# A change to a kernel

A Trainium2 kernel in raw Bass. Each change is traced through the code before it is run; then its result is given, and at the end why.

## The inputs

From the reference program:

~~~python
kernel_name = 'mk_flamingo_gated_d2_seqx_r8_8509d0'
~~~

The reference program's inputs, by name, type and shape:

~~~text
x: float32 [4, 512, 128]
ctx_1024: float32 [4, 77, 128]
itok_BxS_8_8191: int32 [4, 512]
itok_BxS2_1_8191: int32 [4, 77]
mask_BxSxS2_if1: int32 [4, 512, 77]
g_xattn: float32 [2]
g_ffn: float32 [2]
L0_xattn_Wq: float32 [128, 128]
L0_xattn_Wk: float32 [128, 128]
L0_xattn_Wv: float32 [128, 128]
L0_xattn_Wo: float32 [128, 128]
L0_xattn_bo: float32 [128]
L0_ffn_w_router: float32 [128, 8]
L0_ffn_w1: float32 [8, 128, 512]
L0_ffn_b1: float32 [8, 512]
L0_ffn_w2: float32 [8, 512, 128]
L0_ffn_b2: float32 [8, 128]
L1_xattn_W_q: float32 [128, 128]
L1_xattn_W_k: float32 [128, 128]
L1_xattn_W_v: float32 [128, 128]
L1_xattn_W_o: float32 [128, 128]
L1_ffn_gate_w: float32 [8, 128]
L1_ffn_w1: float32 [512, 8, 128]
L1_ffn_b1: float32 [8, 512]
L1_ffn_w2: float32 [128, 8, 512]
L1_ffn_b2: float32 [8, 128]
~~~

## The kernel

This version passes the check below. Parts that the changes do not touch are left out, as marked.

~~~python
from contextlib import ExitStack
import numpy as np
import concourse.bass as bass
from concourse import mybir
F32, F32R, BF16 = mybir.dt.float32, mybir.dt.float32r, mybir.dt.bfloat16
I32, U32 = mybir.dt.int32, mybir.dt.uint32
ALU, ACT, AX = mybir.AluOpType, mybir.ActivationFunctionType, mybir.AxisListType
B, Q, KV, D, H, HD = 4, 512, 77, 128, 16, 8
E, F, TOPK = 8, 512, 2
P = 128
LAYERS = 2
NT = B * Q // P
TPB = Q // P
G = 4
JH = H // G
GK = JH * KV
PW = GK + 1
NC3 = 3
CH = PW // NC3
FC = F // P
BW = FC + D
SLOTS = B * Q * TOPK // P + E - 1
# ... lines 23 to 33 left out
C_P = C_TK + PAIRS
C_HM = C_P + 1
# ... lines 36 to 43 left out
def constant_table():
# ... lines 45 to 54 left out
    for j in range(JH):
        c[:96, C_HM + j] = (p[:96] % 32) // HD == j
    ratio = 2.0 ** (-8.0 / H)
    slope = np.array([ratio ** i for i in range(1, H + 1)], np.float32)
    high = (((slope.view(np.uint32) + 0x800) >> 12) << 12).astype(np.uint32).view(np.float32)
    for r, part in ((2, high), (3, slope - high), (4, high), (5, slope - high)):
        c[96 + r, C_NEG:C_NEG + H] = -part
# ... lines 62 to 64 left out
    c[:H, C_SL] = slope
    for layer in range(LAYERS):
        for n in range(NC3):
            for i in range(CH):
                r = n * CH + i
                at = C_BD + (layer * NC3 + n) * 32
                if r < GK:
                    c[i, at + HD * (r // KV):at + HD * (r // KV) + HD] = 1.0
# ... lines 73 to 79 left out
def build(nc, x, ctxT, attnw, bo, gates, posq, posk, mask, router, w1, w2, b1, b2, consts, out):
    ctx = ExitStack()
    with ctx:
        def sb(name, shape, dt=F32):
            return ctx.enter_context(nc.sbuf_tensor(name, shape, dt))
        made = {}
        def sem(name):
            if name not in made:
                made[name] = ctx.enter_context(nc.semaphore(name))
# ... lines 89 to 100 stand in the diff
        rden = sb("rden", [P, 256])
        pos = sb("pos", [P, B * Q], F32R)
        maskb = sb("maskb", [P, NT, KV], BF16)
        nanrow = sb("nanrow", [P, NT])
        W1 = sb("W1", [P, E * F])
        W2 = sb("W2", [P, E * FC * D])
        BB = sb("BB", [P, E * BW])
        scratch = sb("scratch", [P, 4004])
        tgbo = sb("tgbo", [P, D])
# ... lines 110 to 114 left out
        stat = sb("stat", [P, TPB, 6])
        mv = sb("mv", [P, TPB, 2])
        rstd = sb("rstd", [P, 3, TPB])
        mx = sb("mx", [P, 2, 8])
        arenaA = sb("arenaA", [P, 6144])
        arenaB = sb("arenaB", [P, 4216])
        PT = arenaA[0:CH, :].rearrange("p (u m q) -> p u m q", u=2, m=G * NC3)
        Dm = arenaB[:, 0:2 * 2 * GK].rearrange("p (n g k) -> p n g k", n=2, g=2)
        Pr = arenaB[:, 4 * GK:4 * GK + 2 * G * PW].rearrange("p (u g k) -> p u g k", u=2, g=G)
        OT = arenaB[:, 3704:4216].rearrange("p (u q) -> p u q", u=2)
        GX = arenaA[:, 0:RING * D].rearrange("p (n d) -> p n d", n=RING)
        W1s = arenaA[:, RING * D:RING * D + 4 * F].rearrange("p (n f) -> p n f", n=4)
# ... lines 127 to 130 left out
        cmp1 = arenaA[:, 0:1024].rearrange("p (t e f) -> p t e f", t=NT, e=E)
        cmp2 = arenaA[:, 1024:2048].rearrange("p (t e f) -> p t e f", t=NT, e=E)
        ohlo = arenaA[:, 2048:4096].bitcast(BF16).rearrange("p (n c) -> p n c", n=PAIRS)
        ohhi = arenaA[:, 4096:4096 + PAIRS * SLOTS // 2].bitcast(BF16).rearrange("p (n c) -> p n c", n=PAIRS)
        ohpt = arenaA[:, 4736:4736 + PAIRS * SLOTS].bitcast(BF16).rearrange("p (n c) -> p n c", n=PAIRS)
        Yin = arenaA[:, 0:4096].rearrange("p (k t d) -> p k t d", k=TOPK, t=NT)
        posi = W1[96:128, 0:2048].bitcast(I32)
        posf = W1[96:128, 2048:4096]
# ... lines 139 to 147 stand in the diff
        kpf = scratch[0:H, 1848:1848 + B * KV]
# ... lines 149 to 155 stand in the diff
        slot = ql32[:, 384:416].rearrange("p (t k) -> p t k", k=TOPK)
        slotb = ql32[:, 416:480].rearrange("p (a n) -> p a n", a=2)
# ... lines 158 to 177 stand in the diff
            return (SLOTS - j + 3) // 4
        ident = cst[:, C_ID:C_ID + P]
        x_v = x.rearrange("(t p) d -> p t d", p=P)
        out_v = out.rearrange("(t p) d -> p t d", p=P)
        block = ctx.enter_context(nc.Block())
        @block.sync
        def _(sp):
            sp.dma_start(scratch[:, 1232:1232 + B * KV], ctxT).then_inc(sem("ctx_in"), 16)
            sp.dma_start(aw[:, 0], attnw[:, 0]).then_inc(sem("aw_in0"), 16)
            for b in range(B):
                sp.dma_start(X[:, TPB * b:TPB * b + TPB, :], x_v[:, TPB * b:TPB * b + TPB, :])\
                  .then_inc(sem(f"x_in{b}"), 16)
# ... lines 190 to 201 stand in the diff
                for j in range(JH):
                    k = 0
                    while k < KV:
                        n, r = divmod(KV * j + k, CH)
                        m = min(CH - r, KV - k)
                        src = Vs[l][k:k + m, :].rearrange("k (b g j d) -> k (b g) j d", b=B, g=G, j=JH)
# ... lines 208 to 233 stand in the diff
            for h in range(H):
                g, j = divmod(h, JH)
                for r, src in enumerate((kph, kpl)):
                    dst = kaug[96 + r:97 + r, 1, B * g:B * g + B, j, :].bitcast(F32)
                    sp.dma_start(dst, src[h:h + 1, :].bitcast(F32).rearrange("p (b k) -> p b k", b=B))\
                      .then_inc(sem("kbias_in"), 16)
            def expert_weights(l):
                sp.dma_start(W1[:, :], w1[l]).then_inc(sem(f"ew_in{l}"), 16)
                sp.dma_start(W2[:, :], w2[l]).then_inc(sem(f"ew_in{l}"), 16)
                biases = BB[:, :].rearrange("p (e c) -> p e c", c=BW)
# ... lines 244 to 264 stand in the diff
                for b in range(B):
                    for k in range(TOPK):
                        sp.dma_start(Yin[:, k, TPB * b:TPB * b + TPB, :], yv[:, k, TPB * b:TPB * b + TPB, :])\
# ... lines 268 to 274 stand in the diff
                  .then_inc(sem("out_done"), 16)
            sp.wait_ge(sem("out_done"), 16 * B)
        @block.gpsimd
        def _(pool):
            chain = [0]
            def link(ins):
                chain[0] += 1
                ins.then_inc(sem("pool_chain"), 1)
                pool.wait_ge(sem("pool_chain"), chain[0])
            def apart(name, count):
                pool.wait_ge(sem(name), count)
            pool.memset(vbd[:, :, :, :, :], 0.0).then_inc(sem("vbd_zero"), 1)
            pool.memset(onesb[:, :], 1.0).then_inc(sem("ones_ready"), 1)
            pool.memset(Pr[:, :, :, GK:PW], 1.0).then_inc(sem("pad_ready0"), 1)
            pool.wait_ge(sem("cst_in"), 16)
            pool.tensor_copy(identb[:, :], ident).then_inc(sem("identb_ready"), 1)
            pool.tensor_copy(trib[:, :], cst[:, C_TRI:C_TRI + P]).then_inc(sem("trib_ready"), 1)
            def biased(b):
                pool.wait_ge(sem("xn_ready0"), b + 1)
                pool.tensor_tensor(X[:, TPB * b:TPB * b + TPB, :], X[:, TPB * b:TPB * b + TPB, :],
                                   tgbo[:, :].unsqueeze(1).to_broadcast([P, TPB, D]), ALU.add)\
                    .then_inc(sem("xb_ready0"), 1)
                apart("xb_ready0", b + 1)
            pool.wait_ge(sem("tg_ready"), 1)
            pool.wait_ge(sem("bo_in"), 16)
            link(pool.tensor_scalar(tgbo[:, :], tgbo[:, :], tg[:, 0:1], None, ALU.mult))
            biased(0)
            biased(1)
            neg = cst[96:128, C_NEG:C_NEG + H].rearrange("p (g j) -> p g j", g=G)
            kc = kaug[96:128, 1, :, :, :].rearrange("p (g b) j k -> p g b j k", g=G)
            for g in range(G):
                pool.tensor_copy(kc[:, g], neg[:, g, :].unsqueeze(1).unsqueeze(3).to_broadcast([32, B, JH, KV]))\
                    .then_inc(sem("kconst_ready"), 1)
                apart("kconst_ready", g + 1)
            pool.wait_ge(sem("kpos_in"), 16)
            link(pool.tensor_copy(kpf, kpi))
            link(pool.tensor_scalar(kpf, kpf, cst[0:H, C_SL:C_SL + 1], None, ALU.mult))
# ... lines 312 to 324 stand in the diff
            link(pool.tensor_tensor(posf, posf, posh.bitcast(F32), ALU.subtract))
            link(pool.tensor_scalar(posf, posf, cst[96:128, C_QA + 1:C_QA + 2],
                                    cst[96:128, C_QA + 2:C_QA + 3], ALU.mult, ALU.add))
            link(pool.tensor_scalar(posh, posh.bitcast(F32), cst[96:128, C_QA:C_QA + 1], None, ALU.mult))
            pool.tensor_tensor(pos[96:128, :], posh.bitcast(F32), posf, ALU.add).then_inc(sem("pos_ready"), 1)
            apart("pos_ready", 1)
            pool.wait_ge(sem("mask_in"), 16)
            link(pool.tensor_scalar(mcnt, mski, 0.0, None, ALU.is_equal))
# ... lines 333 to 339 stand in the diff
                    pool.wait_ge(sem("y_ready0"), SLOTS)
                    for j in range(4):
                        pool.wait_ge(sem(f"scat{j}"), 16 * scatters_of(j))
                    pool.memset(Pr[:, :, :, GK:PW], 1.0).then_inc(sem("pad_ready1"), 1)
                    apart("pad_ready1", 1)
                    for b in range(B):
                        pool.wait_ge(sem("xn_ready1"), b + 1)
                        pool.wait_ge(sem("mask_ready"), 1)
                        pool.tensor_tensor(X[:, TPB * b:TPB * b + TPB, :], X[:, TPB * b:TPB * b + TPB, :],
                                           nanrow[:, TPB * b:TPB * b + TPB].unsqueeze(2).to_broadcast([P, TPB, D]),
# ... lines 350 to 357 left out
                pool.wait_ge(sem(f"resid{l}"), B * 2)
                for s in range(RING):
                    gather(s)
                for s in range(SLOTS):
                    if s + RING < SLOTS:
# ... lines 363 to 365 left out
                    pool.indirect_dma_start(yd[l], bass.IndirectOffsetOnAxis(ap=sidx[:, s:s + 1], axis=0),
                                            Yb[:, s % 4, :], None, bounds_check=TOPK * B * Q - 1,
                                            oob_is_err=False).then_inc(sem(f"scat{s % 4}"), 16)
        @block.scalar
        def _(act):
            act.dma_start(cst[:, :], consts).then_inc(sem("cst_in"), 16)
            act.dma_start(gt[:, :], gates.to_broadcast([P, 4])).then_inc(sem("gt_in"), 16)
# ... lines 373 to 403 stand in the diff
                        n = 2 * t + hf
                        act.wait_ge(sem(f"sub{l}"), n + 1)
                        if t >= 2:
# ... lines 407 to 419 stand in the diff
                        dst = PT[:, v % 2, NC3 * g:NC3 * g + NC3, P * (t % 2):P * (t % 2) + P]
                        act.activation(dst, bank(4 + m % 2)[0:CH, 0:NC3 * P].rearrange("p (c q) -> p c q", c=NC3),
# ... lines 422 to 427 stand in the diff
                    if b >= 2:
                        act.wait_ge(sem(f"lg_ps{l}"), b - 1)
                    act.activation(xnT[:, b % 2, :], bank(b), ACT.Copy).then_inc(sem(f"xmt_ready{l}"), 1)
                act.wait_ge(sem(f"lsub{l}"), 1)
                act.activation(ex, tmpE, ACT.Exp).then_inc(sem(f"lexp{l}"), 1)
            def experts(l):
# ... lines 434 to 439 left out
                def w1_copy(s, c):
# ... lines 441 to 443 left out
                    act.activation(W1s[:, c % 4, :], W1[:, bass.ds(e, F)], ACT.Copy)\
# ... lines 445 to 457 left out
                for s in range(SLOTS - TAIL, SLOTS):
                    gelu(s, s)
            for l in range(LAYERS):
                attention(l)
                routing(l)
                experts(l)
        @block.tensor
# ... lines 465 to 500 stand in the diff
                    if n >= 2:
                        pe.wait_ge(sem(f"sub{l}"), n - 1)
                    for g in (2 * hf, 2 * hf + 1):
                        at = P * (t % TPB)
                        rhs = kaug[0:K, l, B * g + b, :, :].rearrange("p j k -> p (j k)")
                        last = pe.matmul(bank(g)[:, 0:GK], qaug[0:K, b % 2, g, at:at + P], rhs,
                                         start=True, stop=(l == 0))
                        if l:
                            last = pe.matmul(bank(g)[:, 0:GK].rearrange("p (j k) -> p j k", j=JH), identb[:, :],
                                             maskb[:, t, :].unsqueeze(1).to_broadcast([P, JH, KV]),
                                             start=False, stop=True)
                    last.then_inc(sem(f"s_ps{l}"), 1)
            def turn(l, t):
                for g in range(G):
                    m = G * t + g
                    if g % 2 == 0:
                        pe.wait_ge(sem(f"exp{l}"), 2 * t + g // 2 + 1)
# ... lines 518 to 521 left out
                    for c in range(NC3):
                        last = pe.transpose(bank(4 + m % 2)[0:CH, P * c:P * c + P],
                                            Pr[:, t % 2, g, CH * c:CH * c + CH], ident)
                    last.then_inc(sem(f"pt_ps{l}"), 1)
            def values(l, v):
                b = v // 2
                pe.wait_ge(sem(f"pt_ready{l}"), 2 * G * (v + 1))
# ... lines 529 to 532 left out
                for den in range(2):
                    for c in range(NC3):
                        for g in range(G):
                            at = C_BD + (l * NC3 + c) * 32
                            lhs = cst[0:CH, at:at + 32] if den else vbd[:, l, c, G * b + g, :]
                            last = pe.matmul(bank(6)[32 * g:32 * g + 32, 256 * den:256 * den + 256], lhs,
                                             PT[:, v % 2, NC3 * g + c, :], start=(c == 0), stop=(c == NC3 - 1))
# ... lines 540 to 572 stand in the diff
                        values(l, t // 2)
                out_product(l, NT // 2 - 1)
            def routing(l):
                for b in range(B):
                    pe.wait_ge(sem(f"xm_ready{l}"), b + 1)
                    for i in range(TPB):
                        last = pe.transpose(bank(b)[:, P * i:P * i + P], XM[:, TPB * b + i, :], ident)
                    last.then_inc(sem(f"xmt_ps{l}"), 1)
                if l == 0:
                    pe.wait_ge(sem("rw_in"), 16)
                pe.wait_ge(sem(f"resid{l}"), 2 * B)
                for b in range(B):
                    pe.wait_ge(sem(f"xmt_ready{l}"), b + 1)
                    for i in range(TPB):
                        t = TPB * b + i
                        last = pe.matmul(bank(7)[:, E * t:E * t + E], xnT[:, b % 2, P * i:P * i + P],
                                         rw[:, l, :], start=True, stop=True)
                    last.then_inc(sem(f"lg_ps{l}"), 1)
# ... lines 591 to 594 left out
                place = bank(6)[:, 0:(NT + 1) * E]
                pe.matmul(place[:, 0:NT * E], trib[:, :], Ab[:, :, :].rearrange("p t e -> p (t e)"),
                          start=True, stop=False, skip_group_check=True)
                for t in range(NT):
                    n = NT - t
                    last = pe.matmul(place[:, E * (t + 1):].rearrange("p (t e) -> p t e", e=E), onesb[:, :],
                                     Ab[:, t, :].unsqueeze(1).to_broadcast([P, n, E]),
                                     start=False, stop=(t == NT - 1), skip_group_check=True)
                last.then_inc(sem(f"place_ps{l}"), 1)
                pe.wait_ge(sem(f"onehot{l}"), 1)
                for n in range(PAIRS):
                    last = pe.matmul(bank(5)[:, 0:2 * SLOTS], ohlo[:, n, :], ohpt[:, n, :],
                                     start=(n == 0), stop=(n == PAIRS - 1))
                last.then_inc(sem(f"inv_ps{l}"), 1)
            def experts(l):
# ... lines 610 to 614 left out
                def x_turn(s, c, i):
# ... lines 616 to 618 left out
                    pe.transpose(bank(c % 2)[:, 0:P], GX[:, c % RING, :], ident).then_inc(sem(f"xT_ps{l}"), 1)
                def up(s, c):
# ... lines 621 to 624 left out
                    for n in range(FC):
                        last = pe.matmul(bank(2 + c % 2)[:, P * n:P * n + P], W1s[:, c % 4, P * n:P * n + P],
                                         XT[:, c % 2, :], start=True, stop=True)
                    last.then_inc(sem(f"h_ps{l}"), 1)
                def down(s, c):
# ... lines 630 to 632 left out
                    for n in range(FC):
                        last = pe.matmul(bank(6 + c % 2)[:, 0:D], ge[:, c % 4, P * n:P * n + P],
                                         W2[:, bass.ds(at[c] + n * D, D)], start=(n == 0), stop=(n == FC - 1))
                    last.then_inc(sem(f"yt_ps{l}"), 1)
# ... lines 637 to 649 left out
                    steps(i, HEAD, RING)
                for s in range(SLOTS - TAIL, SLOTS):
                    load_expert(s, s)
                    if s + 2 < SLOTS:
# ... lines 654 to 659 stand in the diff
        @block.vector
        def _(dve):
            chain = [0]
            def link(ins):
                chain[0] += 1
                ins.then_inc(sem("dve_chain"), 1)
                dve.wait_ge(sem("dve_chain"), chain[0])
            def normalise(src, dst):
                for i in range(TPB):
                    last = dve.bn_stats(stat[:, i, :], src[:, i, :])
                link(last)
                for i in range(TPB):
                    last = dve.bn_aggr(mv[:, i, :], stat[:, i, :])
                link(last)
                y, yi, var, t = rstd[:, 0, :], rstd[:, 0, :].bitcast(I32), rstd[:, 1, :], rstd[:, 2, :]
                link(dve.tensor_scalar(var, mv[:, :, 1], LN_EPS, None, ALU.add))
                link(dve.tensor_scalar(yi, var.bitcast(I32), 1, None, ALU.logical_shift_right))
                link(dve.tensor_scalar(yi, yi, -1.0, float(0x5F3759DF), ALU.mult, ALU.add))
                for _ in range(3):
                    link(dve.tensor_tensor(t, y, y, ALU.mult))
                    link(dve.tensor_tensor(t, t, var, ALU.mult))
                    link(dve.tensor_scalar(t, t, -0.5, 1.5, ALU.mult, ALU.add))
                    link(dve.tensor_tensor(y, y, t, ALU.mult))
                for i in range(TPB):
                    last = dve.tensor_scalar(dst[:, i, :], src[:, i, :], mv[:, i, 0:1], y[:, i:i + 1],
                                             ALU.subtract, ALU.mult)
                return last
            def batch_tiles(t, b):
                return t[:, TPB * b:TPB * b + TPB, :]
            def norm_x(l, b):
                if l == 0:
                    dve.wait_ge(sem(f"x_in{b}"), 16)
                else:
                    dve.wait_ge(sem("xnd_in0"), 16 * B)
# ... lines 694 to 718 stand in the diff
                dve.tensor_tensor(OT[:, v % 2, :], bank(6)[:, 0:256], rden[:, :], ALU.mult)\
                   .then_inc(sem(f"ot_ready{l}"), 1)
            def residual(l, v):
                dve.wait_ge(sem(f"y_ps{l}"), v + 1)
                dve.wait_ge(sem(f"xb_ready{l}"), v // 2 + 1)
                xs = X[:, 2 * v:2 * v + 2, :]
                ins = dve.scalar_tensor_tensor(out=xs, in0=bank(7)[:, 0:256].rearrange("p (t d) -> p t d", t=2),
                                               scalar=tg[:, l:l + 1], in1=xs, op0=ALU.mult, op1=ALU.add)
                ins.then_inc(sem(f"resid{l}"), 1)
                if v % 2:
                    b = v // 2
                    dve.wait_ge(sem(f"resid{l}"), v + 1)
                    dve.wait_ge(sem(f"xt_ps{l}"), b + 1)
                    normalise(batch_tiles(X, b), batch_tiles(XM, b)).then_inc(sem(f"xm_ready{l}"), 1)
            def attention(l):
                if l == 0:
# ... lines 735 to 762 stand in the diff
                        residual(l, t // 2 - 2)
                    if t % 2 == 0 and t >= 2:
                        divide(l, t // 2 - 1)
                residual(l, NT // 2 - 2)
                divide(l, NT // 2 - 1)
                residual(l, NT // 2 - 1)
            def routing(l):
                dve.wait_ge(sem(f"lg_ps{l}"), B)
                link(dve.tensor_copy(L, bank(7)[:, 0:NT * E].rearrange("p (t e) -> p t e", e=E)))
                full = [P, NT, E, E]
                other = L.unsqueeze(2).to_broadcast(full)
                own = L.unsqueeze(3).to_broadcast(full)
                dve.tensor_tensor(cmp1, other, own, ALU.is_equal)
                link(dve.tensor_reduce(small[:, 0, :], L, AX.X, ALU.max))
                dve.tensor_tensor(cmp1, cmp1, cst[:, C_LT:C_LT + E * E].rearrange("p (e f) -> p e f", e=E)
                                  .unsqueeze(1).to_broadcast(full), ALU.mult)
                dve.tensor_tensor(tmpE, L, small[:, 0, :].unsqueeze(2).to_broadcast([P, NT, E]),
                                  ALU.subtract).then_inc(sem(f"lsub{l}"), 1)
                link(dve.tensor_tensor(cmp2, other, own, ALU.is_gt))
                link(dve.tensor_tensor(cmp1, cmp1, cmp2, ALU.add))
                link(dve.tensor_reduce(rank, cmp1, AX.X, ALU.add))
                dve.tensor_scalar(Ab[:, :, :], rank, 1.5, None, ALU.is_lt).then_inc(sem(f"chosen{l}"), 1)
                for k in range(TOPK):
                    last = dve.tensor_scalar(M[:, k, :, :], rank, float(k), None, ALU.is_equal)
                link(last)
                dve.wait_ge(sem(f"lexp{l}"), 1)
                link(dve.tensor_reduce(small[:, 1, :], ex, AX.X, ALU.add))
                link(dve.reciprocal(small[:, 2, :], small[:, 1, :]))
                link(dve.tensor_scalar(small[:, 2, :], small[:, 2, :], tg[:, 2 + l:3 + l], None, ALU.mult))
                for k in range(TOPK):
                    link(dve.tensor_tensor(tmpE, ex, M[:, k, :, :], ALU.mult))
                    link(dve.tensor_reduce(small[:, 3, :], tmpE, AX.X, ALU.add))
                    link(dve.tensor_tensor(wk[:, k, :], small[:, 3, :], small[:, 2, :], ALU.mult))
                dve.wait_ge(sem(f"place_ps{l}"), 1)
                place = bank(6)[:, 0:NT * E].rearrange("p (t e) -> p t e", e=E)
                count = bank(6)[:, NT * E:(NT + 1) * E]
                link(dve.tensor_copy(tbl[:, 0, :], count))
# ... lines 800 to 839 left out
                dve.tensor_tensor(sidx[:, :], idf[:, 0, :], idf[:, 2, :], ALU.add).then_inc(sem(f"sidx_ready{l}"), 1)
            def experts(l):
# ... lines 842 to 846 left out
                def x_copy(s, c):
# ... lines 848 to 850 left out
                    dve.tensor_copy(XT[:, c % 2, :], bank(c % 2)[:, 0:P]).then_inc(sem(f"xT_ready{l}"), 1)
# ... lines 852 to 889 left out
            def combine(l, b):
                dve.wait_ge(sem(f"y_in{l}{b}"), 16 * TOPK)
                for k in range(TOPK):
                    for t in range(TPB * b, TPB * b + TPB):
                        last = dve.scalar_tensor_tensor(out=X[:, t, :], in0=Yin[:, k, t, :], scalar=wk[:, k, t:t + 1],
# ... lines 895 to 897 left out
                last.then_inc(sem(f"x_done{l}"), 1)
# ... lines 899 to 950 left out
~~~

## The check

Each version is built for the chip and then run in the instruction-level simulator with its race detector on. The run must end, and the outputs must be finite and agree with the reference within bounds. A version can fail by a data race, a semaphore race, a deadlock, NaN or inf, wrong values, a read of memory that it has not written, or a refusal by the build. The simulator fills memory that was never written with NaN and refuses most reads of bytes that still belong to an earlier tile.

## Change 1, to the kernel above

~~~diff
--- before.py
+++ after.py
@@ -89,12 +89,12 @@
             return made[name]
         cst = sb("cst", [P, C_END])
         aw = sb("aw", [P, LAYERS, 4, D])
+        wq3 = sb("wq3", [P, LAYERS, G, 3, 32])
         rw = sb("rw", [P, LAYERS, E])
         X = sb("X", [P, NT, D])
         XM = sb("XM", [P, NT, D])
         xnT = sb("xnT", [P, 2, Q])
-        qhi = sb("qhi", [P, Q], F32R)
-        qlo = sb("qlo", [P, Q], F32R)
+        misc = sb("misc", [P, 2 * Q])
         qaug = sb("qaug", [P, 2, G, Q], F32R)
         kaug = sb("kaug", [P, LAYERS, G * B, JH, KV], F32R)
         vbd = sb("vbd", [CH, LAYERS, NC3, B * G, 32])
@@ -139,9 +139,6 @@
         posh = W2[96:128, 0:2048].bitcast(F32R)
         KR = [W2[0:96, 1232 * l:1232 * l + 1232].bitcast(F32R) for l in range(LAYERS)]
         Vs = [W2[0:KV, 2464 + 512 * l:2464 + 512 * l + 512] for l in range(LAYERS)]
-        Khl = arenaA[:, 4912:6144]
-        Kh = [Khl[:, 616 * l:616 * l + 308].bitcast(F32R) for l in range(LAYERS)]
-        Kl = [Khl[:, 616 * l + 308:616 * l + 616].bitcast(F32R) for l in range(LAYERS)]
         mski = scratch[:, 0:NT * KV].bitcast(I32)
         ctxs = scratch[:, 1232:1232 + B * KV]
         kpi = scratch[0:H, 1540:1540 + B * KV].bitcast(I32)
@@ -149,7 +146,9 @@
         kph = scratch[0:H, 2156:2156 + B * KV].bitcast(F32R)
         kpl = scratch[0:H, 2464:2464 + B * KV].bitcast(F32R)
         mcnt = scratch[:, 2772:2772 + NT * KV]
-        qh32, ql32 = qhi[:, :].bitcast(F32), qlo[:, :].bitcast(F32)
+        wk3 = misc[:, 0:LAYERS * 3 * D].rearrange("p (l g a c) -> p l g a c", l=LAYERS, g=G, a=3)
+        w3 = (wq3, wk3)
+        qh32, ql32 = misc[:, 0:Q], misc[:, Q:2 * Q]
         L, rank, ex, tmpE = (qh32[:, 128 * i:128 * i + 128].rearrange("p (t e) -> p t e", e=E) for i in range(4))
         M = ql32[:, 0:256].rearrange("p (k t e) -> p k t e", k=TOPK, e=E)
         n16 = ql32[:, 256:384].rearrange("p (e t) -> p e t", e=E)
@@ -158,20 +157,30 @@
         xof = arenaB[0:1, 0:SLOTS * E].rearrange("p (s e) -> p s e", e=E)
         Ab = sb("Ab", [P, NT, E], BF16)
         wk = sb("wk", [P, TOPK, NT])
-        small = sb("small", [P, 4, NT])
+        small = rden[:, 168:168 + 4 * NT].rearrange("p (a t) -> p a t", a=4)
         tbl = sb("tbl", [P, 4, E])
         sloti = sb("sloti", [P, 3, PAIRS], I32)
         xoff = sb("xoff", [1, SLOTS + 1])
         xofi = sb("xofi", [1, 2, SLOTS + 1], I32)
-        idf = sb("idf", [P, 3, SLOTS])
+        idf = rden[:, 0:3 * SLOTS].rearrange("p (a s) -> p a s", a=3)
+        idi = rden[:, 128:128 + SLOTS].bitcast(I32)
         gidx = sb("gidx", [P, SLOTS], U32)
         sidx = sb("sidx", [P, SLOTS], U32)
-        idi = sb("idi", [P, SLOTS], I32)
         PS = ctx.enter_context(nc.psum_tensor("PS", [P, 8 * 512], F32))
         def bank(n):
             return PS[:, 512 * n:512 * n + 512]
         xnd = [nc.dram_tensor(f"xnd{l}", (B * Q, D), F32, kind="Internal").ap() for l in range(LAYERS)]
         yd = [nc.dram_tensor(f"yd{l}", (TOPK * B * Q, D), F32, kind="Internal").ap() for l in range(LAYERS)]
+        def k_banks(l):
+            return PS[:, 2048 * l:2048 * l + 2048].rearrange("p (g c) -> p g c", g=G)[:, :, 0:B * KV]
+        def k_heads(engine, j):
+            src, dst = KR[0].bitcast(F32).rearrange("p (n k) -> p n k", k=KV), kaug[0:96, 0, :, j, :]
+            only = cst[0:96, C_HM + j:C_HM + j + 1]
+            if engine is nc.scalar:
+                return nc.scalar.activation(dst, src, ACT.Copy, scale=only)
+            return nc.vector.tensor_scalar(dst, src, only, None, ALU.mult)
+        def q_count(b, g):
+            return 1 if b == 0 else G * b + g - 2
         def gathers_of(j):
             return (SLOTS - j + RING - 1) // RING
         def scatters_of(j):
@@ -190,12 +199,6 @@
             sp.dma_start(aw[:, 1], attnw[:, 1]).then_inc(sem("aw_in1"), 16)
             sp.dma_start(mski, mask.rearrange("(t p) k -> p t k", p=P)).then_inc(sem("mask_in"), 16)
             sp.dma_start(rw[:, :, :], router).then_inc(sem("rw_in"), 16)
-            def spread_k(l):
-                sp.wait_ge(sem("kl_ready"), l + 1)
-                for g in range(G):
-                    for part, src in enumerate((Kh[l], Kl[l], Kh[l])):
-                        sp.dma_start(KR[l][32 * part:32 * part + 32, 308 * g:308 * g + 308].bitcast(F32),
-                                     src[32 * g:32 * g + 32, :].bitcast(F32)).then_inc(sem(f"kr_in{l}"), 16)
             def spread_v(l):
                 sp.wait_ge(sem("v_ready"), l + 1)
                 sp.wait_ge(sem("vbd_zero"), 1)
@@ -208,26 +211,17 @@
                         sp.dma_start(vbd[r:r + m, l, n, :, HD * j:HD * j + HD], src[:, :, j, :])\
                           .then_inc(sem(f"vbd_in{l}"), 16)
                         k += m
-            def spread_q(l, b):
-                u = b % 2
-                sp.wait_ge(sem(f"qlo_ready{l}"), b + 1)
-                if l:
+            def positions(b):
+                if b == 0:
                     sp.wait_ge(sem("pos_ready"), 1)
-                    if b < 2:
-                        sp.wait_ge(sem("s_ps0"), 2 * NT)
-                if b >= 2:
-                    sp.wait_ge(sem(f"s_ps{l}"), 2 * TPB * (b - 1))
-                for g in range(G):
-                    for part, src in enumerate((qhi, qhi, qlo)):
-                        sp.dma_start(qaug[32 * part:32 * part + 32, u, g, :].bitcast(F32),
-                                     src[32 * g:32 * g + 32, :].bitcast(F32)).then_inc(sem(f"qa_in{l}{b}"), 16)
-                    if l:
-                        sp.dma_start(qaug[96:128, u, g, :].bitcast(F32), pos[96:128, Q * b:Q * b + Q].bitcast(F32))\
-                          .then_inc(sem(f"qa_in{l}{b}"), 16)
-            spread_k(0)
-            spread_q(0, 0)
+                if b < 2:
+                    sp.wait_ge(sem("s_ps0"), 2 * NT)
+                else:
+                    sp.wait_ge(sem("s_ps1"), 2 * TPB * (b - 1))
+                sp.dma_start(qaug[96:128, b % 2, :, :].bitcast(F32),
+                             pos[96:128, Q * b:Q * b + Q].bitcast(F32).unsqueeze(1).to_broadcast([32, G, Q]))\
+                  .then_inc(sem(f"pos_in{b}"), 16)
             spread_v(0)
-            spread_k(1)
             spread_v(1)
             sp.wait_ge(sem("kbias_ready"), 1)
             sp.wait_ge(sem("kconst_ready"), G)
@@ -244,21 +238,23 @@
                 sp.dma_start(biases[:, :, 0:FC], b1[l]).then_inc(sem(f"ew_in{l}"), 16)
                 sp.dma_start(biases[:, :, FC:BW], b2[l:l + 1].to_broadcast([P, E, D])).then_inc(sem(f"ew_in{l}"), 16)
             for l in range(LAYERS):
-                for b in range(1, B):
-                    if l == 0 and b == 2:
-                        sp.wait_ge(sem("pos_ready"), 1)
-                        sp.wait_ge(sem("kaug_ready"), 1)
-                        sp.wait_ge(sem("kaug_ready1"), JH)
-                        sp.wait_ge(sem("vbd_in0"), 16 * 6)
-                        sp.wait_ge(sem("vbd_in1"), 16 * 6)
-                        sp.wait_ge(sem("kbias_in"), 16 * 2 * H)
-                        sp.wait_ge(sem("mask_ready"), 1)
-                        expert_weights(0)
-                    spread_q(l, b)
+                if l == 0:
+                    sp.wait_ge(sem("pos_ready"), 1)
+                    sp.wait_ge(sem("kaug_ready"), 1)
+                    sp.wait_ge(sem("kaug_ready1"), JH)
+                    sp.wait_ge(sem("vbd_in0"), 16 * 6)
+                    sp.wait_ge(sem("vbd_in1"), 16 * 6)
+                    expert_weights(0)
+                else:
+                    positions(2)
+                    positions(3)
                 for b in range(B):
                     sp.wait_ge(sem(f"xm_ready{l}"), b + 1)
                     sp.dma_start(xnd[l].rearrange("(t p) d -> p t d", p=P)[:, TPB * b:TPB * b + TPB, :],
                                  XM[:, TPB * b:TPB * b + TPB, :]).then_inc(sem(f"xnd_in{l}"), 16)
+                if l == 0:
+                    positions(0)
+                    positions(1)
                 for j in range(4):
                     sp.wait_ge(sem(f"scat{j}"), 16 * (l + 1) * scatters_of(j))
                 yv = yd[l].rearrange("(k t p) d -> p k t d", k=TOPK, p=P)
@@ -268,7 +264,6 @@
                           .then_inc(sem(f"y_in{l}{b}"), 16)
                 if l == 0:
                     expert_weights(1)
-                    spread_q(1, 0)
             for b in range(B):
                 sp.wait_ge(sem("x_done1"), b + 1)
                 sp.dma_start(out_v[:, TPB * b:TPB * b + TPB, :], X[:, TPB * b:TPB * b + TPB, :])\
@@ -312,13 +307,14 @@
             link(pool.tensor_copy(kph, kpf))
             pool.tensor_tensor(kpl, kpf, kph.bitcast(F32), ALU.subtract).then_inc(sem("kbias_ready"), 1)
             apart("kbias_ready", 1)
-            pool.wait_ge(sem("kr_in1"), 16 * 3 * G)
+            pool.wait_ge(sem("kl_ready"), 2)
             for j in range(JH):
                 pool.tensor_scalar(kaug[0:96, 1, :, j, :],
                                           KR[1].bitcast(F32).rearrange("p (n k) -> p n k", k=KV),
                                    cst[0:96, C_HM + j:C_HM + j + 1], None, ALU.mult)\
                     .then_inc(sem("kaug_ready1"), 1)
                 apart("kaug_ready1", j + 1)
+            biased(2)
             pool.wait_ge(sem("qpos_in"), 16)
             link(pool.tensor_copy(posf, posi))
             link(pool.tensor_copy(posh, posf))
@@ -333,7 +329,6 @@
             pool.tensor_scalar(maskb[:, :, :], mcnt.rearrange("p (t k) -> p t k", t=NT), -BIG, None, ALU.mult)\
                 .then_inc(sem("maskb_ready"), 1)
             apart("maskb_ready", 1)
-            biased(2)
             biased(3)
             for l in range(LAYERS):
                 if l:
@@ -373,31 +368,50 @@
             act.dma_start(tgbo[:, :], bo.to_broadcast([P, D])).then_inc(sem("bo_in"), 16)
             act.dma_start(kpi, posk.to_broadcast([H, B * KV])).then_inc(sem("kpos_in"), 16)
             act.dma_start(posi, posq.to_broadcast([32, B * Q])).then_inc(sem("qpos_in"), 16)
+            def triple(l, w):
+                act.activation(w3[w][:, l], aw[:, l, w, :].rearrange("p (g c) -> p g c", g=G).unsqueeze(2)
+                               .to_broadcast([P, G, 3, 32]), ACT.Copy).then_inc(sem("w3_ready"), 1)
+            act.wait_ge(sem("aw_in0"), 16)
+            triple(0, 1)
+            triple(0, 0)
             act.wait_ge(sem("gt_in"), 16)
             act.activation(tg[:, :], gt[:, :], ACT.Tanh).then_inc(sem("tg_ready"), 1)
             def k_high(l):
                 act.wait_ge(sem("k_ps"), l + 1)
-                act.activation(Kh[l], bank(l)[:, 0:B * KV], ACT.Copy, scale=HD ** -0.5).then_inc(sem("kh_ready"), 1)
+                act.activation(KR[l].rearrange("p (g c) -> p g c", g=G), k_banks(l)[0:96], ACT.Copy,
+                               scale=HD ** -0.5).then_inc(sem("kh_ready"), 1)
             def v_copy(l):
                 act.wait_ge(sem("v_ps"), l + 1)
                 act.activation(Vs[l], bank(2 + l)[0:KV, :], ACT.Copy).then_inc(sem("v_ready"), 1)
             def xnT_copy(l, b):
                 act.wait_ge(sem(f"xt_ps{l}"), b + 1)
                 act.activation(xnT[:, b % 2, :], bank(7), ACT.Copy).then_inc(sem(f"xt_ready{l}"), 1)
-            def q_high(l, b):
-                act.wait_ge(sem(f"q_ps{l}"), b + 1)
-                if b:
-                    act.wait_ge(sem(f"qa_in{l}{b - 1}"), 16 * G * (4 if l else 3))
-                act.activation(qhi[:, :], bank(7), ACT.Copy).then_inc(sem(f"qhi_ready{l}"), 1)
+            def q_high(l, b, g):
+                act.wait_ge(sem(f"q_ps{l}"), q_count(b, g))
+                if g is None:
+                    if l:
+                        act.wait_ge(sem("s_ps0"), 2 * NT)
+                    act.activation(qaug[0:96, 0, :, :], PS[0:96, 0:G * 512].rearrange("p (g c) -> p g c", g=G),
+                                   ACT.Copy).then_inc(sem(f"qhi_ready{l}"), 1)
+                    return
+                if b >= 2:
+                    act.wait_ge(sem(f"s_ps{l}"), 2 * TPB * (b - 1))
+                act.activation(qaug[0:96, b % 2, g, :], bank(7)[0:96, :], ACT.Copy).then_inc(sem(f"qhi_ready{l}"), 1)
             def attention(l):
                 if l == 0:
                     k_high(0)
+                    act.wait_ge(sem("aw_in1"), 16)
+                    triple(1, 1)
+                    triple(1, 0)
+                    v_copy(0)
+                    v_copy(1)
+                    act.wait_ge(sem("kl_ready"), 1)
+                    for j in (2, 3):
+                        k_heads(act, j).then_inc(sem("kaug_a"), 1)
                 xnT_copy(l, 0)
-                q_high(l, 0)
-                if l == 0:
-                    v_copy(0)
+                q_high(l, 0, None)
+                if l == 0:
                     k_high(1)
-                    v_copy(1)
                 for t in range(NT):
                     b = t // TPB
                     for hf in range(2):
@@ -407,13 +421,11 @@
                             act.wait_ge(sem(f"pt_ps{l}"), G * (t - 1))
                         act.activation(Pr[:, t % 2, 2 * hf:2 * hf + 2, 0:GK], Dm[:, hf, :, :], ACT.Exp)\
                            .then_inc(sem(f"exp{l}"), 1)
-                    if t % TPB == 1 and b + 1 < B:
-                        q_high(l, b + 1)
+                    if t % TPB in (1, 2) and b + 1 < B:
+                        q_high(l, b + 1, 2 * (t % TPB - 1))
                     v = t // 2
                     if t % 2 == 0 and v >= 2:
                         act.wait_ge(sem(f"o_ps{l}"), v - 1)
-                    if l == 0 and t == 2:
-                        act.wait_ge(sem("kr_in1"), 16 * 3 * G)
                     for g in range(G):
                         m = G * t + g
                         act.wait_ge(sem(f"pt_ps{l}"), m + 1)
@@ -422,6 +434,8 @@
                                        ACT.Copy).then_inc(sem(f"pt_ready{l}"), 1)
                     if t % TPB == 0 and b + 1 < B:
                         xnT_copy(l, b + 1)
+                    if t % TPB in (1, 2) and b + 1 < B:
+                        q_high(l, b + 1, 2 * (t % TPB - 1) + 1)
             def routing(l):
                 for b in range(B):
                     act.wait_ge(sem(f"xmt_ps{l}"), b + 1)
@@ -465,36 +479,52 @@
         def _(pe):
             pe.wait_ge(sem("cst_in"), 16)
             pe.wait_ge(sem("ctx_in"), 16)
-            def k_and_v(l):
-                pe.wait_ge(sem(f"aw_in{l}"), 16)
-                pe.matmul(bank(l)[:, 0:B * KV], aw[:, l, 1, :], ctxs, start=True, stop=True)\
-                  .then_inc(sem("k_ps"), 1)
+            def three(l, w, g):
+                return w3[w][:, l, g, :, :].rearrange("p a c -> p (a c)")
+            def k_product(l):
+                for g in range(G):
+                    last = pe.matmul(k_banks(l)[0:96, g, :], three(l, 1, g), ctxs, start=True, stop=True)
+                last.then_inc(sem("k_ps"), 1)
+            def v_product(l):
                 for b in range(B):
-                    last = pe.matmul(bank(2 + l)[0:KV, P * b:P * b + P], ctxs[:, KV * b:KV * b + KV],
+                    last = pe.matmul(bank(4 + l)[0:KV, P * b:P * b + P], ctxs[:, KV * b:KV * b + KV],
                                      aw[:, l, 2, :], start=True, stop=True)
                 last.then_inc(sem("v_ps"), 1)
-            sent = [0, 0]
+            reader = {}
+            def take_bank7(l):
+                if l in reader:
+                    pe.wait_ge(sem(reader[l][0]), reader[l][1])
             def xn_turn(l, b):
                 pe.wait_ge(sem(f"xn_ready{l}"), b + 1)
-                if sent[l]:
-                    pe.wait_ge(sem(f"resid{l}"), sent[l])
+                take_bank7(l)
                 for i in range(TPB):
                     last = pe.transpose(bank(7)[:, P * i:P * i + P], XM[:, TPB * b + i, :], ident)
                 last.then_inc(sem(f"xt_ps{l}"), 1)
-            def q_product(l, b):
+                reader[l] = (f"xt_ready{l}", b + 1)
+            def q_product(l, b, g):
                 pe.wait_ge(sem(f"xt_ready{l}"), b + 1)
-                pe.matmul(bank(7), aw[:, l, 0, :], xnT[:, b % 2, :], start=True, stop=True)\
-                  .then_inc(sem(f"q_ps{l}"), 1)
+                if b:
+                    take_bank7(l)
+                    reader[l] = (f"qlo_ready{l}", q_count(b, g))
+                for h in (range(G) if b == 0 else (g,)):
+                    last = pe.matmul(bank(h if b == 0 else 7)[0:96, :], three(l, 0, h), xnT[:, b % 2, :],
+                                     start=True, stop=True)
+                last.then_inc(sem(f"q_ps{l}"), 1)
             def scores(l, t):
                 b = t // TPB
                 if t == 0:
-                    pe.wait_ge(sem("kaug_ready" if l == 0 else "kaug_ready1"), 1 if l == 0 else JH)
-                    if l:
+                    if l == 0:
+                        pe.wait_ge(sem("kaug_ready"), 1)
+                        pe.wait_ge(sem("kaug_a"), 2)
+                    else:
+                        pe.wait_ge(sem("kaug_ready1"), JH)
                         pe.wait_ge(sem("kbias_in"), 16 * 2 * H)
                         pe.wait_ge(sem("maskb_ready"), 1)
                         pe.wait_ge(sem("identb_ready"), 1)
                 if t % TPB == 0:
-                    pe.wait_ge(sem(f"qa_in{l}{b}"), 16 * G * (4 if l else 3))
+                    pe.wait_ge(sem(f"qlo_ready{l}"), q_count(b, G - 1))
+                    if l:
+                        pe.wait_ge(sem(f"pos_in{b}"), 16)
                 K = P if l else 96
                 for hf in range(2):
                     n = 2 * t + hf
@@ -540,33 +570,45 @@
                 last.then_inc(sem(f"o_ps{l}"), 1)
             def out_product(l, v):
                 pe.wait_ge(sem(f"ot_ready{l}"), v + 1)
-                if v:
-                    pe.wait_ge(sem(f"resid{l}"), v)
-                pe.wait_ge(sem(f"qlo_ready{l}"), min(1 + (v + 3) // 2, B))
+                take_bank7(l)
+                reader[l] = (f"resid{l}", v + 1)
                 for i in range(2):
                     last = pe.matmul(bank(7)[:, P * i:P * i + P], OT[:, v % 2, P * i:P * i + P],
                                      aw[:, l, 3, :], start=True, stop=True)
                 last.then_inc(sem(f"y_ps{l}"), 1)
-                sent[l] += 1
             def attention(l):
                 if l == 0:
-                    k_and_v(0)
+                    pe.wait_ge(sem("w3_ready"), 1)
+                    k_product(0)
+                    pe.wait_ge(sem("aw_in0"), 16)
+                    v_product(0)
+                    pe.wait_ge(sem("aw_in1"), 16)
+                    v_product(1)
                 xn_turn(l, 0)
-                q_product(l, 0)
-                if l == 0:
-                    k_and_v(1)
-                    pe.wait_ge(sem("kl_ready"), 2)
+                if l == 0:
+                    pe.wait_ge(sem("kl_ready"), 1)
+                    pe.wait_ge(sem("w3_ready"), 2)
+                q_product(l, 0, None)
+                if l == 0:
                     pe.wait_ge(sem("v_ready"), 2)
+                    pe.wait_ge(sem("w3_ready"), 3)
+                    k_product(1)
+                    reader[0] = ("kl_ready", 2)
+                pe.wait_ge(sem(f"qlo_ready{l}"), 1)
                 scores(l, 0)
                 for t in range(NT):
                     b = t // TPB
                     if t + 1 < NT:
                         scores(l, t + 1)
-                    if t % TPB == 1 and b + 1 < B:
-                        q_product(l, b + 1)
+                    if t % TPB in (1, 2) and b + 1 < B:
+                        q_product(l, b + 1, 2 * (t % TPB - 1))
+                    if l == 0 and t == 0:
+                        pe.wait_ge(sem("kl_ready"), 2)
                     turn(l, t)
                     if t % TPB == 0 and b + 1 < B:
                         xn_turn(l, b + 1)
+                    if t % TPB in (1, 2) and b + 1 < B:
+                        q_product(l, b + 1, 2 * (t % TPB - 1) + 1)
                     if t % 2:
                         if t > 1:
                             out_product(l, t // 2 - 1)
@@ -654,6 +696,8 @@
                         up(s + 2, s + 2)
                     down(s, s)
             for l in range(LAYERS):
+                if l:
+                    pe.wait_ge(sem("w3_ready"), 4)
                 attention(l)
                 routing(l)
                 experts(l)
@@ -694,25 +738,34 @@
                 normalise(batch_tiles(X, b), batch_tiles(XM, b)).then_inc(sem(f"xn_ready{l}"), 1)
             def k_low(l):
                 dve.wait_ge(sem("kh_ready"), l + 1)
-                dve.scalar_tensor_tensor(out=Kl[l], in0=bank(l)[:, 0:B * KV], scalar=HD ** -0.5,
-                                         in1=Kh[l].bitcast(F32), op0=ALU.mult, op1=ALU.subtract)\
+                low = KR[l][32:64].rearrange("p (g c) -> p g c", g=G)
+                dve.scalar_tensor_tensor(out=low, in0=k_banks(l)[32:64], scalar=HD ** -0.5,
+                                         in1=low.bitcast(F32), op0=ALU.mult, op1=ALU.subtract)\
                    .then_inc(sem("kl_ready"), 1)
-            def q_low(l, b):
-                dve.wait_ge(sem(f"qhi_ready{l}"), b + 1)
-                dve.tensor_tensor(qlo[:, :], bank(7), qhi[:, :].bitcast(F32), ALU.subtract)\
-                   .then_inc(sem(f"qlo_ready{l}"), 1)
-            def soft(l, n):
-                dve.wait_ge(sem(f"s_ps{l}"), n + 1)
-                hf = n % 2
-                s = PS[:, 1024 * hf:1024 * hf + 1024].rearrange("p (g c) -> p g c", g=2)[:, :, 0:GK]\
-                    .rearrange("p g (j k) -> p g j k", j=JH)
-                m = mx[:, hf, :].rearrange("p (g j) -> p g j", g=2)
-                link(dve.tensor_reduce(m, s, AX.X, ALU.max))
-                if n >= 2:
-                    dve.wait_ge(sem(f"exp{l}"), n - 1)
-                dve.tensor_tensor(Dm[:, hf, :, :].rearrange("p g (j k) -> p g j k", j=JH), s,
-                                  m.unsqueeze(3).to_broadcast([P, 2, JH, KV]), ALU.subtract)\
-                   .then_inc(sem(f"sub{l}"), 1)
+            def q_low(l, b, g):
+                dve.wait_ge(sem(f"qhi_ready{l}"), q_count(b, g))
+                if g is None:
+                    low, ps = qaug[64:96, 0, :, :], PS[64:96, 0:G * 512].rearrange("p (g c) -> p g c", g=G)
+                else:
+                    low, ps = qaug[64:96, b % 2, g, :], bank(7)[64:96, :]
+                dve.tensor_tensor(low, ps, low.bitcast(F32), ALU.subtract).then_inc(sem(f"qlo_ready{l}"), 1)
+            def soft(l, t):
+                ready = []
+                for hf in range(2):
+                    dve.wait_ge(sem(f"s_ps{l}"), 2 * t + hf + 1)
+                    s = PS[:, 1024 * hf:1024 * hf + 1024].rearrange("p (g c) -> p g c", g=2)[:, :, 0:GK]\
+                        .rearrange("p g (j k) -> p g j k", j=JH)
+                    m = mx[:, hf, :].rearrange("p (g j) -> p g j", g=2)
+                    dve.tensor_reduce(m, s, AX.X, ALU.max).then_inc(sem("dve_chain"), 1)
+                    chain[0] += 1
+                    ready.append((s, m, chain[0]))
+                for hf, (s, m, count) in enumerate(ready):
+                    dve.wait_ge(sem("dve_chain"), count)
+                    if t >= 1:
+                        dve.wait_ge(sem(f"exp{l}"), 2 * t + hf - 1)
+                    dve.tensor_tensor(Dm[:, hf, :, :].rearrange("p g (j k) -> p g j k", j=JH), s,
+                                      m.unsqueeze(3).to_broadcast([P, 2, JH, KV]), ALU.subtract)\
+                       .then_inc(sem(f"sub{l}"), 1)
             def divide(l, v):
                 dve.wait_ge(sem(f"o_ps{l}"), v + 1)
                 link(dve.reciprocal(rden[:, :], bank(6)[:, 256:512]))
@@ -735,28 +788,25 @@
                     norm_x(0, 0)
                     dve.wait_ge(sem("cst_in"), 16)
                     k_low(0)
-                    q_low(0, 0)
+                    dve.wait_ge(sem("kl_ready"), 1)
+                    for j in (0, 1):
+                        last = k_heads(nc.vector, j)
+                    last.then_inc(sem("kaug_ready"), 1)
+                q_low(l, 0, None)
+                if l == 0:
+                    k_low(1)
                     norm_x(0, 1)
-                    dve.wait_ge(sem("kr_in0"), 16 * 3 * G)
-                    for j in range(JH):
-                        last = dve.tensor_scalar(kaug[0:96, 0, :, j, :],
-                                                 KR[0].bitcast(F32).rearrange("p (n k) -> p n k", k=KV),
-                                                 cst[0:96, C_HM + j:C_HM + j + 1], None, ALU.mult)
-                    last.then_inc(sem("kaug_ready"), 1)
-                    k_low(1)
-                else:
-                    q_low(l, 0)
                 for t in range(NT):
                     b = t // TPB
-                    soft(l, 2 * t)
-                    soft(l, 2 * t + 1)
-                    if l == 0 and t == 5:
+                    soft(l, t)
+                    if l == 0 and t == 12:
                         dve.wait_ge(sem("maskb_ready"), 1)
                         link(dve.tensor_reduce(nanrow[:, :], mcnt.rearrange("p (t k) -> p t k", t=NT), AX.X, ALU.min))
                         link(dve.tensor_scalar(nanrow[:, :], nanrow[:, :], -HUGE, 10.0, ALU.mult, ALU.mult))
                         dve.tensor_scalar(nanrow[:, :], nanrow[:, :], 0.0, None, ALU.mult).then_inc(sem("mask_ready"), 1)
-                    if t % TPB == 1 and b + 1 < B:
-                        q_low(l, b + 1)
+                    if t % TPB in (1, 2) and b + 1 < B:
+                        for g in (0, 1):
+                            q_low(l, b + 1, 2 * (t % TPB - 1) + g)
                     if t % TPB == 2 and b + 2 < B:
                         norm_x(l, b + 2)
                     if t % 2 == 0 and t >= 4:
~~~

### Trace

1. The hunks in order.
- SBUF: `wq3` is added. `qhi`/`qlo` become `misc`. `small`, `idf` and `idi` move into `rden`. `wk3` lies in `misc`. `Kh`/`Kl` go.
- Helpers: `k_banks`, `k_heads` and `q_count` are new.
- SP: `spread_k` and `spread_q` go and `positions` comes in. The gate before `expert_weights(0)` loses `kbias_in` and `mask_ready`.
- Pool: it waits on `kl_ready` 2 instead of `kr_in1`, and `biased(2)` moves earlier.
- ACT: `triple`, four-bank `k_high`, heads 2 and 3 under `kaug_a`, and `q_high` per group.
- PE: tripled weights, V in banks 4 and 5, `take_bank7`/`reader`, and `q_product` per group at t%4 = 1 and 2.
- DVE: `k_low` and `q_low` work in place, `soft` takes a whole turn, and the NaN mask moves to t = 12.

2. Sizes. `wq3` is 2·4·3·32 = 768 words, 3072 B. `misc` equals the old pair. The removed `small` (64), `idf` (117, as SLOTS = 39) and `idi` (39) give back 880 B. Growth is 2192 B; the total needs left-out constants and cannot be formed. `wk3` takes 768 of 1024 words. In `rden`, `idf` uses 0:117, `idi` 128:167 and `small` 168:232, all inside 256 and disjoint.

3. Operand legality. `k_banks(l)[32:64]` with `KR[l][32:64]`, and PSUM 64:96 with `qaug[64:96]`, use the same start partition on each side, with one PSUM input. Each matmul output stays in one bank. Nothing here calls for a refusal.

4. Start-up PSUM, layer 0. `k_product(0)` fills banks 0-3 and V fills 4 and 5. `xn_turn(0,0)` uses bank 7. `q_product(0,0,None)` overwrites banks 0-3 after `kl_ready` 1, and that increment follows both `k_high(0)` and `k_low(0)`. `k_product(1)` takes banks 4-7 after `v_ready` 2, and `xt_ready0` 1 was already waited for. `scores(0,0)` rewrites banks 0-3 after `qlo_ready0` 1. `turn(0,0)` enters banks 4 and 5 after `kl_ready` 2. Every reader of a bank precedes its next writer.

5. Does `expert_weights(0)` overwrite `KR[0]` while ACT still reads it for heads 2 and 3? SP has no `kaug_a` wait. It waits for `kaug_ready1` 4, which needs `kl_ready` 2, then `kh_ready` 2 from `k_high(1)`, queued on ACT behind those two head instructions. The Trainium skill states that ScalarE's queue is strict FIFO. This chain orders them.

6. Start-up waits. PE needs `w3_ready` 1, xn, `kl_ready` 1, `xt_ready` 1, `v_ready` 2, `w3_ready` 3 and `qlo_ready` 1. ACT gives the triples, `k_high(0)`, V, the heads, `xnT_copy`, `q_high` and `k_high(1)`. DVE gives the norm, `k_low(0)`, its heads, `q_low` and `k_low(1)`. Each wait's producer stands before anything that depends on it, so start-up proceeds.

7. `soft(l, t)` issues both reductions before either subtraction. Could `mx[:, 0]` be rewritten while the turn before still reads it? Reduction hf 0 at turn t waits for `s_ps` 2t+1, and PE made that after `sub` 2t-1, which is the turn-before subtraction for hf 0. For hf 1 the counts are 2t+2 and 2t. `Dm` waits for `exp` 2t+hf-1, the right reader. Closed.

8. `q_count`: b = 0 gives 1; b = 1 gives 2, 3, 4, 5; b = 2 gives 6, 7, 8, 9; b = 3 gives 10 to 13. The increments agree, one per call.

9. First trips of the bank 7 sequence in layer 0.
- t = 0: `xn_turn(0,1)` waits for `kl_ready` 2; reader becomes `xt_ready0` 2.
- t = 1: q(1,0), turn, q(1,1). DVE does `q_low` for both after `soft(1)`.
- t = 2: q(1,2), turn, q(1,3); reader is `qlo_ready0` 5. DVE does `q_low` for both, `norm_x(0,2)`, then `divide(0)` on `o_ps` 1.
- t = 3: `out_product(0)` waits for `ot_ready` 1 and `qlo` 5; reader is `resid0` 1.
- t = 4: `xn_turn(0,2)` waits for `resid0` 1. DVE runs `residual(0)` at t = 4 with no `q_low` in front, since 4 % 4 = 0. Reader becomes `xt_ready0` 3.

10. t = 5. PE runs q(2,0), turn, q(2,1). Then `if t % 2` with t > 1 calls `out_product(0, 1)`, as 5 // 2 - 1 = 1. Its `ot_ready` 2 came from `divide(1)` at DVE t = 4. It sets `reader[l] = (f"resid{l}", v + 1)`, so reader is `resid0` 2. `values(0,2)` leaves it alone.

11. t = 6. After `scores(0,7)`, PE meets `if t % TPB in (1, 2) and b + 1 < B` and calls `q_product(0, 2, 2)`. Its `take_bank7(l)` waits for `resid0` ≥ 2. Who gives the second increment? DVE calls `residual(l, t // 2 - 2)` for even t ≥ 4: t = 4 gives v = 0 and t = 6 gives v = 1. So `residual(0,1)` lies in DVE's own t = 6.

12. Is it before or after the `q_low` pair there? The printed order is `soft`, the mask block, `q_low(l, b + 1, 2 * (t % TPB - 1) + g)`, `norm_x`, and only then `residual`. `q_low(0, 2, 2)` waits for `qhi_ready0` ≥ 4·2+2-2 = 8. ACT makes the eighth in `q_high(0, 2, 2)`, which waits for `q_ps0` ≥ 8. PE has incremented `q_ps0` 1 + 4 + 2 = 7 times; the eighth belongs to the product PE is blocked in front of.

13. Could another increment break it? The other `resid0` increments come from later `residual` calls on DVE. The eighth `q_ps0` has only that PE instruction. The circle is PE (resid0 2) → DVE (qhi_ready0 8) → ACT (q_ps0 8) → PE. It depends on no timing.

14. Remaining places. `biased(2)` waits for `xn_ready0` 3, given at DVE t = 2. `positions` comes later than the blocked point. Whether scratch is reused in the experts depends on left-out lines, also later.

15. The accesses before t = 6 close by the waits listed, and the three-engine cycle at t = 6 of layer 0 is met on every schedule. The forecast is that the run does not end, with PE, ACT and DVE waiting on each other.

Verdict before the run: it deadlocks (chance of passing: 3 in 100).

### Result

The version read memory that it had not written, or went out of bounds.

~~~text
RuntimeError: Attempt to read data for psum tensor PS (id: 1) accessed memory that's partially uninitialized
~~~

## Trying a fix

The message says only that a read of `PS` met unwritten bytes. The change moved V from `bank(2 + l)` to `bank(4 + l)` in `v_product`, but `v_copy` still reads all 512 columns of `bank(2 + l)[0:KV, :]`. At start-up `k_product(0)` writes only columns 0:308 of bank 2, leaving 308:512 unwritten. Step 4 moved the writer and missed this reader. The repair needs reader and writer on one bank; here the reader moves, since K fills banks 0-3. Behind it lies the circle of steps 10 to 13: `q_low(0, 2, 2)` stands before `residual(0, 1)`, while its product waits for `resid0` 2. The same occurs at t = 10 and in layer 1. `residual` therefore goes before the `q_low` pair, keeping the bank 7 waits.

~~~diff
--- before.py
+++ after.py
@@ -383,5 +383,5 @@
             def v_copy(l):
                 act.wait_ge(sem("v_ps"), l + 1)
-                act.activation(Vs[l], bank(2 + l)[0:KV, :], ACT.Copy).then_inc(sem("v_ready"), 1)
+                act.activation(Vs[l], bank(4 + l)[0:KV, :], ACT.Copy).then_inc(sem("v_ready"), 1)
             def xnT_copy(l, b):
                 act.wait_ge(sem(f"xt_ps{l}"), b + 1)
@@ -805,4 +805,6 @@
                         link(dve.tensor_scalar(nanrow[:, :], nanrow[:, :], -HUGE, 10.0, ALU.mult, ALU.mult))
                         dve.tensor_scalar(nanrow[:, :], nanrow[:, :], 0.0, None, ALU.mult).then_inc(sem("mask_ready"), 1)
+                    if t % 2 == 0 and t >= 4:
+                        residual(l, t // 2 - 2)
                     if t % TPB in (1, 2) and b + 1 < B:
                         for g in (0, 1):
@@ -810,6 +812,4 @@
                     if t % TPB == 2 and b + 2 < B:
                         norm_x(l, b + 2)
-                    if t % 2 == 0 and t >= 4:
-                        residual(l, t // 2 - 2)
                     if t % 2 == 0 and t >= 2:
                         divide(l, t // 2 - 1)
~~~

`v_copy` now reads 512 written columns, and `k_product(1)` overwrites banks 4 and 5 only after `v_ready` 2. At t = 6 `residual(0, 1)` needs `y_ps0` 2 from PE's t = 5 and `xb_ready0` 1, so it precedes the blocked product without a circle. Counts and space stay unchanged. The remaining risk is scratch reuse in left-out lines, now that the weight gate lacks `kbias_in` and `mask_ready`; passing is somewhat more likely than not. Chance of passing: 66 in 100.

The patched version passed the check.

The run confirms the two edits together: no unwritten read was met and the run ended, though the patched version was not run on a chip. Neither edit was run alone, so that the second was needed rests on the code. The patch cures the bank mismatch and removes the circle by order, with every bank 7 wait kept. It gives up only that `q_low` may run ahead of `residual` at t = 6 and 10, and `norm_x` at t = 6.

## Why change 1 failed

The deciding rule is the checker's: most reads of unwritten bytes are refused, this `ACT.Copy` read of `PS` among them, and a semaphore on the producer does not help when the reader names another bank. Before the change `v_product` and `v_copy` both named `bank(2 + l)`, and K stayed in banks 0 and 1.

The second fault has its own rule: instructions on one engine start in program order, so a wait cannot be met by an increment that stands behind it through other engines. Before the change `out_product` waited for a `qlo_ready` count, and no Q product came directly after an odd turn's `out_product`.

By the code a chip would be harmed too (not run). `Vs[l]` would receive layer 0's K projection of groups 2 and 3 plus whatever the bank held before, and never V. The Trainium skill's page "PSUM — Partial Sum Buffer" says that nothing resets PSUM data within a process and that the first kernel of a fresh process reads 0.0, so the unwritten part would be old contents or zeros.

The trace in hindsight. Step 4 went wrong. It states "V fills 4 and 5" and ends "Every reader of a bank precedes its next writer" without opening the reader, which stands as a context line in the ACT hunk. Setting that line beside `v_product` would have shown the failure. Step 6 passed over V as an item in a list, checking its semaphore but not its bytes. Its conclusion "so start-up proceeds" is false for this run, which stops at `v_copy(0)`. Step 15's claim that the accesses before t = 6 close is false, and so are its claim that the cycle is met on every schedule and the forecast of how the run fails.

The cycle of steps 10 to 13 holds by the code but comes later, so the failing run never reached it. The patched version lacks it, because `residual` now stands before the `q_low` pair; no run showed the cycle by itself.

To carry over. When a change moves a product to another PSUM bank, find every instruction that reads the result, including those on unchanged lines, and compare bank, partitions and column count with what was written; a matching semaphore does not show a matching address.
